# A change to a kernel

A Trainium2 kernel in raw Bass. Each change is traced through the code before it is run; then its result is given, and at the end why.

## The inputs

The reference program's inputs, by name, type and shape:

~~~text
x: float32 [6250, 512]
src: int32 [100000]
dst: int32 [100000]
L0_gnn_W_self1: float32 [512, 512]
L0_gnn_W_neigh1: float32 [512, 512]
L0_gnn_b1: float32 [512]
L0_gnn_W_self2: float32 [512, 512]
L0_gnn_W_neigh2: float32 [512, 512]
L0_gnn_b2: float32 [512]
L0_ffn_Wg: float32 [512, 8]
L0_ffn_W1: float32 [8, 512, 512]
L0_ffn_b1: float32 [8, 512]
L0_ffn_W2: float32 [8, 512, 512]
L0_ffn_b2: float32 [8, 512]
L0_ffn_gamma: float32 [8, 512]
L0_ffn_beta: float32 [8, 512]
~~~

## The kernel

This version passes the check below. Parts that the changes do not touch are left out, as marked.

~~~python
from contextlib import ExitStack
import numpy as np
import concourse.bass as bass
from concourse import mybir
F32 = mybir.dt.float32
F32R = mybir.dt.float32r
I32 = mybir.dt.int32
U32 = mybir.dt.uint32
ALU = mybir.AluOpType
ACT = mybir.ActivationFunctionType
AX = mybir.AxisListType
P = 128
N, D, E = 6250, 512, 100000
NE = 8
KC = D // P
NT = -(-N // P)
LAST = N - P
EPS = 1e-5
ST = 17
RING = 6
EB, EP = 7, 112
ET = EB * EP
ETP = ET + ST
FAR = 1.0e6
CHUNKS = {0: 6, 6: 6, 12: 5}
SELW = 3
LN_ROWS = 4
LN_CH = -(-N // (P * LN_ROWS))
WSPLIT_AT = (6, 10)
REGION = (NT + 1) * P
YT = 2 * NT + NE + 1
TQ = YT + 1
CB = 7
def start_of(g):
    return min(g * P, LAST)
def build(nc, x, src, dst, w_self1, w_neigh1, b1, w_self2, w_neigh2, b2, Wg, W1, eb1, W2, eb2, gamma, beta, out):
    xn_d = nc.dram_tensor("xn_scratch", (N, D), F32, kind="Internal").ap()
    h1_d = nc.dram_tensor("h1_scratch", (N, D), F32, kind="Internal").ap()
    x2_d = nc.dram_tensor("x2_scratch", (N, D), F32, kind="Internal").ap()
    disp_d = nc.dram_tensor("dispatch_scratch", (NE * REGION, D), F32, kind="Internal").ap()
    y_d = nc.dram_tensor("expert_out_scratch", (YT * P, D), F32, kind="Internal").ap()
    with ExitStack() as ctx:
        def sem(name):
            return ctx.enter_context(nc.semaphore(name))
        def sbc(c, name, shape, dt=F32):
            return c.enter_context(nc.sbuf_tensor(name, shape, dt))
        def sb(name, shape, dt=F32):
            return sbc(ctx, name, shape, dt)
# ... lines 49 to 52 left out
        srcT = sb("srcT", [P, ETP], I32)
# ... lines 54 to 57 left out
        zero2 = sb("zero2", [2, P], F32R)
        zero_row = sb("zero_row", [2, D], F32R)
        one2 = sb("one2", [2, P], F32R)
        ones_col = sb("ones_col", [P, 2], F32R)
# ... lines 62 to 80 left out
        wg_s = sb("wg_s", [P, KC, NE])
# ... lines 82 to 179 left out
        with ExitStack() as c4:
            c_y = sbc(c4, "c_y", [P, CB, 2, D])
            c_x = sbc(c4, "c_x", [P, CB, D])
            c_t = sbc(c4, "c_t", [P, CB, D])
            c_idx = sbc(c4, "c_idx", [P, CB, 2], I32)
        ps = ctx.enter_context(nc.psum_tensor("ps", [P, 8, 512], F32))
        agg_p, deg_p, aT_p, sT_p, dense_p, xT_p, lg_p, pre_p = (ps[:, i, :] for i in range(8))
        mxT_p, mh_p, mhT_p, my_p = (ps[:, i, :] for i in range(4))
        s_const = sem("s_const")
        s_constv = sem("s_constv")
        s_ln_in = [sem(f"s_ln_in{i}") for i in range(3)]
        s_ln_st = sem("s_ln_st")
        s_ln_mv = sem("s_ln_mv")
# ... lines 193 to 220 left out
        L = [{n: sem(f"s{l + 1}_{n}") for n in names if (n[:4] != "rdeg" if l else n not in
# ... lines 222 to 224 left out
        L_rows = [s_rows + [sem(f"s{l + 1}_rows_loop")] for l in range(2)]
# ... lines 226 to 228 left out
        M = {n: sem(f"m_{n}") for n in ("x xT xHi xLo h relu hT hHi hLo y bst mv std r b norm gam out "
# ... lines 230 to 236 left out
        CONST, CONSTV = 16, 11
        TAB_DONE = 21
        CNT_DONE = 28
        block = ctx.enter_context(nc.Block())
        def value(eng, cell, top):
            return eng.value_load(cell, min_val=0, max_val=top)
        def all_tiles(eng):
            return eng.value_load(tab_tiles[0:1, NE:NE + 1], min_val=2 * NT, max_val=YT - 1)
        def last_but_one(eng):
            return eng.value_load(tab_end[0:1, 0:1], min_val=2 * NT - 2, max_val=YT - 3)
        def weights_hi(act, n, par):
            act.wait_ge(s_raw, n * 32 + 32)
            for m in range(2):
                act.activation(wts[par][:, m, 0], w_raw[:, m], ACT.Copy).then_inc(s_whi, 1)
        def weights_lo(dve, n, par):
            for m in range(2):
                dve.wait_ge(s_whi, n * 2 + m + 1)
                dve.tensor_tensor(wts[par][:, m, 1], w_raw[:, m], wts[par][:, m, 0].bitcast(F32),
                                  ALU.subtract).then_inc(s_wlo, 1)
        def alone(eng, semaphore, v):
            eng.wait_ge(semaphore, v)
            eng.sem_inc(s_passed, 1)
        def within(v, top):
            return v if isinstance(v, int) else v.with_bounds(min_val=0, max_val=top)
        def layer(eng, step, hooks, opening=None, tail=None):
            back = max([d for fs in hooks.values() for _, d in fs] + [0])
            def tile(g):
                at = (lambda t, i: t[0:1, i:i + 1]) if isinstance(g, int) else (lambda t, i: t[0:1, bass.ds(i, 1)])
                x0 = value(eng, at(tab_extra, g), NT * ET)
                x1 = value(eng, at(tab_extra, g + 1), NT * ET)
                t0 = value(eng, at(tab_first, g), ET)
                if opening:
                    opening(g, x0 + g * ST)
                for k in range(ST + 1):
                    for f, d in hooks.get(k, []):
                        if not isinstance(g, int) or g >= d:
                            f(g - d)
                    if k < ST:
                        step(k, g, x0 + (g * ST + k), None, t0 + k)
                with eng.If_lt(eng.to_reg(x0), eng.to_reg(x1)):
                    with eng.Fori(x0, x1) as x:
                        step(ST, g, x + (g + 1) * ST, x, within(t0 + ST + (x - x0), ETP - 1))
                if tail:
                    tail(g)
            for g in range(back + 1):
                tile(g)
            with eng.Fori(back + 1, NT) as g:
                tile(g)
            for g in range(NT, NT + back):
                for k in sorted(hooks):
                    for f, d in hooks[k]:
                        if g - d < NT:
                            f(g - d)
        def ring(k):
            return k % RING if k < ST else RING - 1
        def free_at(k, i):
            if k >= ST:
                return i + RING
            if k >= RING:
                return i + 1
            return i + (RING - k + min(k - (ST % RING - 1), 0))
        def rows_at(t, n):
            return t[start_of(n):start_of(n) + P, :] if isinstance(n, int) else t[bass.ds(n * P, P), :]
        @block.sync
        def _(sp):
            def load_chunk(c):
                r0 = min(c * P * LN_ROWS, N - P * LN_ROWS)
                sp.dma_start(ln_in[c % 3][:], x[r0:r0 + P * LN_ROWS, :].rearrange("(p j) d -> p j d", p=P)) \
                    .then_inc(s_ln_in[c % 3], 16)
            def store_chunk(c):
                r0 = min(c * P * LN_ROWS, N - P * LN_ROWS)
                sp.wait_ge(s_ln_out, c + 1)
                if c == LN_CH - 1:
                    sp.wait_ge(s_xn, 16 * c)
                sp.dma_start(xn_d[r0:r0 + P * LN_ROWS, :].rearrange("(p j) d -> p j d", p=P),
                             ln_out[c % 3][:]).then_inc(s_xn, 16)
            def load_set(n, wa, wb, ba, bb):
                if not (isinstance(n, int) and n == 0):
                    sp.wait_ge(s_wset, n)
                sp.dma_start(w_raw[:, 0], wa.rearrange("(k p) n -> p k n", p=P)).then_inc(s_raw, 16)
                sp.dma_start(w_raw[:, 1], wb.rearrange("(k p) n -> p k n", p=P)).then_inc(s_raw, 16)
                for j, b in enumerate((ba, bb)):
                    sp.dma_start(bias_raw[:, j, :], b.to_broadcast([2, D])).then_inc(s_brow, 16)
# ... lines 320 to 342 left out
            for l, own, res_d, res in ((0, xn_d, h1_d, h_t), (1, h1_d, x2_d, x2_t)):
                S = L[l]
# ... lines 345 to 349 left out
                def load_tile(n):
                    if not (isinstance(n, int) and n == 0):
                        alone(sp, S["selfT"], n)
                        sp.wait_ge(S["self"], n * 16)
                    elif l == 1:
                        sp.wait_ge(L[0]["selfT"], NT)
                    sp.dma_start(self_t[:], rows_at(own, n)).then_inc(S["self"], 16)
                    if l == 1:
                        if not (isinstance(n, int) and n == 0):
                            sp.wait_ge(S["res"], n)
                            sp.wait_ge(S["xt"], n * 16)
                        sp.dma_start(x_t[:], rows_at(x, n)).then_inc(S["xt"], 16)
                def store_tile(n):
                    sp.wait_ge(S["res"], n + 1)
                    if isinstance(n, int):
                        sp.wait_ge(S["store"], 16 * n)
                    sp.dma_start(rows_at(res_d, n), res[:]).then_inc(S["store"], 16)
# ... lines 367 to 380 left out
            def load_x(q):
                row = value(sp, tab_row[0:1, q:q + 1] if isinstance(q, int) else tab_row[0:1, bass.ds(q, 1)],
                            NE * REGION - P)
                if not (isinstance(q, int) and q == 0):
                    sp.wait_ge(M["xT"], q)
                sp.dma_start(m_x[:], disp_d[bass.ds(row, P), :]).then_inc(M["x"], 16)
            def store_y(q):
                alone(sp, M["out"], q + 2)
                sp.dma_start(y_d[q * P:(q + 1) * P, :] if isinstance(q, int) else y_d[bass.ds(q * P, P), :],
                             m_y[:]).then_inc(M["store"], 16)
# ... lines 391 to 402 left out
            def combine_loads(a):
                for j in range(CB):
                    n = a * CB + j
                    if not (isinstance(a, int) and a == 0):
                        alone(sp, s_ct, n - CB + 1)
                        alone(sp, s_cx[j], 16 * a)
                    sp.dma_start(c_x[:, j, :], rows_at(x2_d, n)).then_inc(s_cx[j], 16)
            def combine_stores(a):
                for j in range(CB):
                    n = a * CB + j
                    sp.wait_ge(s_cacc, n + 1)
                    if isinstance(n, int) and n == NT - 1:
                        sp.wait_ge(s_out, 16 * n)
                    sp.dma_start(rows_at(out, n), c_t[:, j, :]).then_inc(s_out, 16)
# ... lines 417 to 425 left out
        def _(pool):
            k = [0]
            def did(ins, wait=False):
                k[0] += 1
                ins.then_inc(s_const, 1)
                if wait:
                    pool.wait_ge(s_const, k[0])
# ... lines 433 to 486 left out
            for l, rows_d in ((0, xn_d), (1, h1_d)):
                S = L[l]
# ... lines 489 to 493 left out
                    pool.iota(ti_i[:], pattern=[[0, NE], [P, NT]], base=0, channel_multiplier=0).then_inc(s_const2, 1)
                    pool.iota(tq_i[:], pattern=[[1, TQ]], base=0, channel_multiplier=0).then_inc(s_const2, 1)
                def gather(k, g, i, x, t):
                    if k in CHUNKS:
                        alone(pool, S["lo"], i + CHUNKS[k])
                        alone(pool, S["idx"], g * len(CHUNKS) + (list(CHUNKS).index(k) + 1))
                    if k == ST:
                        alone(pool, S["lo"], i + ST)
                        pool.tensor_copy(idx[:, k:k + 1], srcT[:, bass.ds(t, 1)]).then_inc(S["idxx"], 1)
                        alone(pool, S["idxx"], x + 1)
                    pool.indirect_dma_start(
                        rows[:, k, :], None, rows_d,
                        bass.IndirectOffsetOnAxis(ap=idx[:, k:k + 1], axis=0)).then_inc(L_rows[l][k], 16)
                def scatter(n):
                    alone(pool, S["posi"], n + 1)
                    for j in range(2):
                        pool.indirect_dma_start(
                            disp_d, bass.IndirectOffsetOnAxis(ap=pos_now[:, j:j + 1], axis=0),
                            xn2_t[:], None) \
                            .then_inc(S["scat"], 16)
                layer(pool, gather, {15: [(scatter, 2)]} if l == 1 else {})
            def load_expert(n, e, par):
                at = (lambda t: t[e:e + 1]) if isinstance(e, int) else (lambda t: t[bass.ds(e, 1)])
                for m, w in enumerate((W1, W2)):
                    pool.dma_start(w_raw[:, m], at(w).rearrange("a (k p) n -> p (a k) n", p=P)).then_inc(s_raw_p, 16)
                for m, b in enumerate((eb1, eb2)):
                    pool.dma_start(bias_raw[:, m, :], at(b).to_broadcast([2, D])).then_inc(s_brow_p, 16)
                affine(e, par)
            def affine(e, par):
                at = (lambda t: t[e:e + 1]) if isinstance(e, int) else (lambda t: t[bass.ds(e, 1)])
                for t, d in ((gam, gamma), (bet, beta)):
                    pool.dma_start(t[:, par], at(d).to_broadcast([P, D])).then_inc(M["aff"], 16)
            pool.wait_ge(L[1]["evac"], NT)
            pool.wait_ge(L[1]["scat"], 32 * NT)
            pool.wait_ge(s_cnt, CNT_DONE)
# ... lines 529 to 531 left out
            load_expert(3, 1, 1)
            pool.wait_ge(L[1]["dense"], NT)
            pool.wait_ge(M["aff"], 64)
            split_set(3, 1)
            qT = all_tiles(pool)
            with pool.Fori(qT, YT) as j:
                pool.dma_start(y_d[bass.ds(j * P, P), :], zrow[:]).then_inc(s_yzero, 16)
            rest = pool.value_load(tab_end[0:1, 1:2], min_val=1, max_val=YT - 2 * NT)
            alone(pool, s_yzero, rest * 16)
# ... lines 541 to 570 left out
        def _(act):
            act.wait_ge(s_const, CONST)
            def ln_sqrt(c):
                act.wait_ge(s_ln_mv, c + 1)
                act.activation(ln_std[c % 2][:], ln_mv[c % 2][:, :, 1], ACT.Sqrt, bias=eps_col[:, 0:1],
                               scale=1.0).then_inc(s_ln_std, 1)
            def ln_norm(c):
                act.wait_ge(s_ln_b, c + 1)
                if c >= 3:
                    act.wait_ge(s_xn, 16 * (c - 2))
                for j in range(LN_ROWS):
                    i = act.activation(ln_out[c % 3][:, j, :], ln_in[c % 3][:, j, :], ACT.Identity,
                                       bias=ln_b[c % 2][:, j:j + 1], scale=ln_r[c % 2][:, j:j + 1])
                i.then_inc(s_ln_out, 1)
# ... lines 585 to 592 left out
            for l in range(2):
                S = L[l]
# ... lines 595 to 597 left out
                act.activation(idx[:, 0:ST], srcT[:, bass.ds(value(act, tab_first[0:1, 0:1], ET), ST)],
                               ACT.Copy).then_inc(S["idx"], len(CHUNKS))
                first_next = [None]
                def next_tile(g, i0):
                    at = tab_first[0:1, g + 1:g + 2] if isinstance(g, int) else tab_first[0:1, bass.ds(g + 1, 1)]
                    first_next[0] = value(act, at, ET)
                def half(k, g, i, x, t):
                    act.wait_ge(L_rows[l][k], (g + (l * NT + 1)) * 16 if x is None else x * 16 + 16)
                    act.wait_ge(S["seg"], free_at(k, i))
                    act.activation(r_hi[:, ring(k), :], rows[:, k, :], ACT.Copy).then_inc(S["hi"], 1)
                    for a, w in CHUNKS.items():
                        if k == a + w - 1 and k < ST:
                            act.activation(idx[:, a:a + w], srcT[:, bass.ds(first_next[0] + a, w)],
                                           ACT.Copy).then_inc(S["idx"], 1)
                def evac(g):
                    act.wait_ge(S["node"], g + 1)
                    if l == 0:
                        act.wait_ge(S["rdeg"], g + 1)
                    act.wait_ge(S["aggT"], g)
                    act.activation(agg_s[:], agg_p, ACT.Identity,
                                   scale=rdeg[:, g:g + 1] if isinstance(g, int) else
                                   rdeg[:, bass.ds(g, 1)]).then_inc(S["evac"], 1)
                def self_hi(n):
                    act.wait_ge(S["selfT"], n + 1)
                    act.wait_ge(S["selfUsed"], n)
                    act.activation(sT[:, 0].rearrange("p k n -> p (k n)"), sT_p, ACT.Copy).then_inc(S["selfHi"], 1)
                def agg_hi(n):
                    act.wait_ge(S["aggT"], n + 1)
                    act.wait_ge(S["dense"], n)
                    act.activation(aT[:, 0].rearrange("p k n -> p (k n)"), aT_p, ACT.Copy).then_inc(S["aggHi"], 1)
                def relu(n):
                    act.wait_ge(S["dense"], n + 1)
                    act.wait_ge(S["store"], n * 16)
                    act.activation(h_t[:], dense_p, ACT.Relu).then_inc(S["res"], 1)
                def sqrt2(n):
                    act.wait_ge(S["mv"], n + 1)
                    act.activation(std[:], mv[:, 1:2], ACT.Sqrt, bias=eps_col[:, 0:1],
                                   scale=1.0).then_inc(S["std"], 1)
                def norm2(n):
                    act.wait_ge(S["nmr"], n + 1)
                    act.wait_ge(S["scat"], n * 32)
                    act.wait_ge(S["xT"], n)
                    act.activation(xn2_t[:], x2_t[:], ACT.Identity, bias=nmr[:, 0:1],
                                   scale=rstd[:, 0:1]).then_inc(S["xn2"], 1)
                def xT_copy(n):
                    act.wait_ge(S["xT"], n + 1)
                    act.wait_ge(S["logit"], n)
                    act.activation(xT[:].rearrange("p k n -> p (k n)"), xT_p, ACT.Copy).then_inc(S["xTc"], 1)
                hooks = {2: [(evac, 1)], 4: [(agg_hi, 1)], 11: [(self_hi, 0)]}
                if l == 0:
                    hooks[10] = [(relu, 1)]
                else:
                    hooks.update({12: [(sqrt2, 1)], 15: [(norm2, 1)], 17: [(xT_copy, 1)]})
                layer(act, half, hooks, opening=next_tile)
            def x_hi(q):
                act.wait_ge(M["xT"], q + 1)
                act.wait_ge(M["h"], q)
                act.activation(m_xT[:, 0].rearrange("p k n -> p (k n)"), mxT_p, ACT.Copy).then_inc(M["xHi"], 1)
            def h_hi(q):
                act.wait_ge(M["hT"], q + 1)
                act.wait_ge(M["y"], q + 1)
                act.activation(m_hT[:, 0].rearrange("p k n -> p (k n)"), mhT_p, ACT.Copy).then_inc(M["hHi"], 1)
            def m_relu(q):
                act.wait_ge(M["h"], q + 1)
                act.wait_ge(M["hT"], q)
                act.activation(m_h[:], mh_p, ACT.Relu).then_inc(M["relu"], 1)
            def m_norm(q):
                act.wait_ge(M["mv"], q + 1)
                act.activation(m_std[:], m_mv[:, 1:2], ACT.Sqrt, bias=eps_col[:, 0:1],
                               scale=1.0).then_inc(M["std"], 1)
                act.wait_ge(M["b"], q + 1)
                act.wait_ge(M["gam"], q)
                act.activation(m_n[:], my_p, ACT.Identity, bias=m_b[:, 0:1],
                               scale=m_r[:, 0:1]).then_inc(M["norm"], 1)
# ... lines 672 to 674 left out
            def tile_m(q):
                if not isinstance(q, int) or q >= 1:
                    h_hi(q - 1)
                if not isinstance(q, int) or q >= 2:
                    m_norm(q - 2)
                m_relu(q)
                x_hi(q + 1)
# ... lines 682 to 692 left out
        def _(dve):
            kv = [0]
            def didv(ins, wait=False):
                kv[0] += 1
                ins.then_inc(s_constv, 1)
                if wait:
                    dve.wait_ge(s_constv, kv[0])
# ... lines 700 to 713 left out
            def t(ins, wait=True):
                kt[0] += 1
                ins.then_inc(s_tab, 1)
                if wait:
                    dve.wait_ge(s_tab, kt[0])
            def ln_stats(c):
                dve.wait_ge(s_ln_in[c % 3], 16 * (c // 3 + 1))
                for j in range(LN_ROWS):
                    i = dve.bn_stats(ln_bst[c % 2][:, j, :], ln_in[c % 3][:, j, :])
                i.then_inc(s_ln_st, 1)
                dve.wait_ge(s_ln_st, c + 1)
                if c >= 2:
                    dve.wait_ge(s_ln_out, c - 1)
                for j in range(LN_ROWS):
                    i = dve.bn_aggr(ln_mv[c % 2][:, j, :], ln_bst[c % 2][:, j, :])
                i.then_inc(s_ln_mv, 1)
            def ln_scale(c):
                dve.wait_ge(s_ln_std, c + 1)
                if c >= 2:
                    dve.wait_ge(s_ln_out, c - 1)
                dve.reciprocal(ln_r[c % 2][:], ln_std[c % 2][:]).then_inc(s_ln_r, 1)
                dve.wait_ge(s_ln_r, c + 1)
                dve.scalar_tensor_tensor(out=ln_b[c % 2][:], in0=ln_mv[c % 2][:, :, 0], scalar=-1.0,
                                         in1=ln_r[c % 2][:], op0=ALU.mult, op1=ALU.mult).then_inc(s_ln_b, 1)
# ... lines 738 to 780 left out
            for l in range(2):
                S = L[l]
# ... lines 783 to 797 left out
                dve.sem_inc(S["lo"], ST)
                def tile_iota(g, i0):
                    dve.wait_ge(S["lo"], i0 + ST)
                    dve.tensor_scalar(iota_g[:], iota[:], start_col[:, bass.ds(g, 1)], None,
                                      ALU.add).then_inc(S["iota"], 1)
                    dve.wait_ge(S["iota"], g + 1)
                def other_half(k, g, i, x, t):
                    if k % SELW == 0 or k == ST:
                        w = min(SELW, ST - k) if k < ST else 1
                        a = ring(k)
                        dve.wait_ge(S["seg"], free_at(k + w - 1, i + (w - 1)))
                        dve.tensor_tensor(
                            sel[:, a:a + w, :], iota_g[:].unsqueeze(1).to_broadcast([P, w, P]),
                            dstT[:, bass.ds(t, w)].unsqueeze(2).to_broadcast([P, w, P]), ALU.is_equal)
                    dve.wait_ge(L_rows[l][k], (g + (l * NT + 1)) * 16 if x is None else x * 16 + 16)
                    dve.wait_ge(S["hi"], i + 1)
                    dve.tensor_tensor(r_lo[:, ring(k), :], rows[:, k, :], r_hi[:, ring(k), :].bitcast(F32),
                                      ALU.subtract).then_inc(S["lo"], 1)
                def degree(g):
                    dve.wait_ge(S["node"], g + 1)
                    dve.tensor_scalar(deg_m[:], deg_p[:, 0:1], 1.0, None, ALU.max).then_inc(S["rdeg0"], 1)
                    dve.wait_ge(S["rdeg0"], g + 1)
                    dve.reciprocal(rdeg[:, g:g + 1] if isinstance(g, int) else rdeg[:, bass.ds(g, 1)],
                                   deg_m[:]).then_inc(S["rdeg"], 1)
                def self_lo(n):
                    dve.wait_ge(S["selfHi"], n + 1)
                    dve.tensor_tensor(sT[:, 1].rearrange("p k n -> p (k n)"), sT_p,
                                      sT[:, 0].rearrange("p k n -> p (k n)").bitcast(F32),
                                      ALU.subtract).then_inc(S["selfLo"], 1)
                def agg_lo(n):
                    dve.wait_ge(S["aggHi"], n + 1)
                    dve.tensor_tensor(aT[:, 1].rearrange("p k n -> p (k n)"), aT_p,
                                      aT[:, 0].rearrange("p k n -> p (k n)").bitcast(F32),
                                      ALU.subtract).then_inc(S["aggLo"], 1)
                def residual(n):
                    dve.wait_ge(S["dense"], n + 1)
                    dve.wait_ge(S["xt"], n * 16 + 16)
                    dve.wait_ge(S["store"], n * 16)
                    dve.wait_ge(S["xn2"], n)
                    dve.scalar_tensor_tensor(out=x2_t[:], in0=dense_p, scalar=0.0, in1=x_t[:], op0=ALU.max,
                                             op1=ALU.add).then_inc(S["res"], 1)
                    dve.wait_ge(S["res"], n + 1)
                    dve.bn_stats(bst[:], x2_t[:]).then_inc(S["bst"], 1)
                    alone(dve, S["bst"], n + 1)
                    dve.bn_aggr(mv[:], bst[:]).then_inc(S["mv"], 1)
                def scales(n):
                    dve.wait_ge(S["std"], n + 1)
                    dve.reciprocal(rstd[:], std[:]).then_inc(S["rstd"], 1)
                    dve.wait_ge(S["rstd"], n + 1)
                    dve.scalar_tensor_tensor(out=nmr[:], in0=mv[:, 0:1], scalar=-1.0, in1=rstd[:],
                                             op0=ALU.mult, op1=ALU.mult).then_inc(S["nmr"], 1)
                def top_two(n):
                    one = (lambda a: a[:, :, n:n + 1]) if isinstance(n, int) else (lambda a: a[:, :, bass.ds(n, 1)])
                    dve.wait_ge(S["logit"], n + 1)
                    dve.tensor_copy(lg[:], lg_p[:, 0:NE]).then_inc(S["lg"], 1)
                    alone(dve, S["lg"], n + 1)
                    dve.max(mx8[:], lg[:]).then_inc(S["mx"], 1)
                    alone(dve, S["mx"], n + 1)
                    dve.max_index(ix8[:], mx8[:], lg[:]).then_inc(S["ix"], 1)
                    dve.tensor_copy(one(top2[:]), mx8[:, 0:2].unsqueeze(2))
                    dve.wait_ge(S["ix"], n + 1)
                    dve.tensor_copy(e01[:], ix8[:, 0:2]).then_inc(S["e01"], 1)
                    dve.wait_ge(S["e01"], n + 1)
                    for j in range(2):
                        dve.tensor_scalar(mask[:, j, :], iota[:, 0:NE], e01[:, j:j + 1], None,
                                          ALU.is_equal).then_inc(S[f"m{j}"], 1)
                    dve.wait_ge(S["m1"], n + 1)
                    dve.tensor_tensor(mask_s[:], mask[:, 0, :], mask[:, 1, :], ALU.add).then_inc(S["msum"], 1)
                def places(n):
                    dve.wait_ge(S["pref"], n + 1)
                    dve.tensor_tensor(place[:], run[:], pre_p[:, 0:NE], ALU.add).then_inc(S["place"], 1)
                    dve.wait_ge(S["place"], n + 1)
                    dve.tensor_tensor(run[:], run[:], pre_p[:, NE:2 * NE], ALU.add).then_inc(S["run"], 1)
                    dve.tensor_tensor(prod[:], mask[:], place[:].unsqueeze(1).to_broadcast([P, 2, NE]),
                                      ALU.mult).then_inc(S["prod"], 1)
                    dve.wait_ge(S["prod"], n + 1)
                    pf = posf[:, n, :] if isinstance(n, int) else posf[:, bass.ds(n, 1), :].rearrange("p a j -> p (a j)")
                    dve.tensor_reduce(out=pf, in_=prod[:], axis=AX.X, op=ALU.add).then_inc(S["pos"], 1)
                    dve.wait_ge(S["pos"], n + 1)
                    alone(dve, S["scat"], n * 32)
                    dve.tensor_copy(pos_now[:], pf).then_inc(S["posi"], 1)
                hooks = {4: [(agg_lo, 1)], 12: [(self_lo, 0)]}
                if l == 0:
                    hooks[1] = [(degree, 1)]
                else:
                    hooks.update({10: [(residual, 1)], 12: [(self_lo, 0), (scales, 1)], 2: [(top_two, 2)],
                                  6: [(places, 2)]})
                layer(dve, other_half, hooks, opening=tile_iota)
            kc = [0]
            def cstep(ins):
                kc[0] += 1
                ins.then_inc(s_cnt, 1)
                dve.wait_ge(s_cnt, kc[0])
# ... lines 891 to 931 left out
            def x_lo(q):
                dve.wait_ge(M["xHi"], q + 1)
                dve.tensor_tensor(m_xT[:, 1].rearrange("p k n -> p (k n)"), mxT_p,
                                  m_xT[:, 0].rearrange("p k n -> p (k n)").bitcast(F32),
                                  ALU.subtract).then_inc(M["xLo"], 1)
            def h_lo(q):
                dve.wait_ge(M["hHi"], q + 1)
                dve.tensor_tensor(m_hT[:, 1].rearrange("p k n -> p (k n)"), mhT_p,
                                  m_hT[:, 0].rearrange("p k n -> p (k n)").bitcast(F32),
                                  ALU.subtract).then_inc(M["hLo"], 1)
            def m_stats(q):
                dve.wait_ge(M["y"], q + 2)
                dve.bn_stats(m_bst[:], my_p).then_inc(M["bst"], 1)
                alone(dve, M["bst"], q + 1)
                dve.bn_aggr(m_mv[:], m_bst[:]).then_inc(M["mv"], 1)
            def m_scales(q):
                dve.wait_ge(M["std"], q + 1)
                dve.reciprocal(m_r[:], m_std[:]).then_inc(M["r"], 1)
                dve.wait_ge(M["r"], q + 1)
                dve.scalar_tensor_tensor(out=m_b[:], in0=m_mv[:, 0:1], scalar=-1.0, in1=m_r[:],
                                         op0=ALU.mult, op1=ALU.mult).then_inc(M["b"], 1)
            def m_affine(q, par, sets):
                alone(dve, s_wset, sets)
                at = lambda t: t[:, bass.ds(par, 1), :].rearrange("p a d -> p (a d)")
                dve.wait_ge(M["norm"], q + 1)
                dve.tensor_tensor(m_ng[:], m_n[:], at(gam), ALU.mult).then_inc(M["gam"], 1)
                dve.wait_ge(M["gam"], q + 1)
                dve.wait_ge(M["store"], q * 16)
                dve.tensor_tensor(m_y[:], m_ng[:], at(bet), ALU.add).then_inc(M["out"], 1)
            def of_tile(eng, table, q, top):
                return value(eng, table[0:1, q:q + 1] if isinstance(q, int) else table[0:1, bass.ds(q, 1)], top)
# ... lines 963 to 965 left out
            def tile_m(q):
                if not isinstance(q, int) or q >= 2:
                    par = of_tile(dve, tab_par, q - 2, 1)
                    sets = of_tile(dve, tab_set, q - 2, NE + 3)
                    m_stats(q - 2)
                if not isinstance(q, int) or q >= 1:
                    h_lo(q - 1)
                if not isinstance(q, int) or q >= 2:
                    m_scales(q - 2)
                    m_affine(q - 2, par, sets)
                x_lo(q + 1)
# ... lines 977 to 1014 left out
        def _(pe):
            pe.wait_ge(s_const, CONST)
            pe.wait_ge(s_tab, 11)
            pe.transpose(ps[0:NT, 4, 0:EP], first_c[:], ident[0:EP, 0:EP])
            pe.transpose(ps[0:NT, 4, P:P + EP], end_c[:], ident[0:EP, 0:EP]).then_inc(s_tabT, 1)
            for j in range(2):
                for b in range(EB):
# ... lines 1022 to 1028 left out
            def product(out_ap, w, lhs, chunks, stop):
                for k in chunks:
                    for a, b in ((0, 0), (1, 0), (0, 1)):
                        i = pe.matmul(out_ap, lhs[:, a, k, :], w[:, b, k, :], start=False,
                                      stop=stop and k == chunks[-1] and (a, b) == (0, 1))
                return i
            pe.wait_ge(s_tab, TAB_DONE)
            for l in range(2):
                S = L[l]
                pe.sem_inc(S["seg"], RING)
                def opening(g, i0):
                    pe.wait_ge(S["evac"], g)
                    pe.matmul(agg_p, zero2[:], zero_row[:], start=True, stop=False)
                    if l == 0:
                        pe.matmul(deg_p[:, 0:2], zero2[:], zero_row[:, 0:2], start=True, stop=False)
                def sums(k, g, i, x, t):
                    a = ring(k)
                    pe.wait_ge(S["lo"], i + (1 + ST))
                    if l == 0:
                        pe.matmul(deg_p[:, 0:2], sel[:, a, :], ones_col[:], start=False, stop=False)
                    pe.matmul(agg_p, sel[:, a, :], r_hi[:, a, :], start=False, stop=False)
                    pe.matmul(agg_p, sel[:, a, :], r_lo[:, a, :], start=False, stop=False).then_inc(S["seg"], 1)
                def closing(g):
                    if l == 0:
                        pe.matmul(deg_p[:, 0:2], zero2[:], zero_row[:, 0:2], start=False, stop=True)
                    pe.matmul(agg_p, zero2[:], zero_row[:], start=False, stop=True).then_inc(S["node"], 1)
                def self_t_t(n):
                    pe.wait_ge(S["self"], n * 16 + 16)
                    pe.wait_ge(S["selfLo"], n)
                    for k in range(KC):
                        i = pe.transpose(sT_p[:, k * P:(k + 1) * P], self_t[:, k * P:(k + 1) * P], ident[:])
                    i.then_inc(S["selfT"], 1)
                def agg_t(n):
                    pe.wait_ge(S["evac"], n + 1)
                    pe.wait_ge(S["aggLo"], n)
                    for k in range(KC):
                        i = pe.transpose(aT_p[:, k * P:(k + 1) * P], agg_s[:, k * P:(k + 1) * P], ident[:])
                    i.then_inc(S["aggT"], 1)
                def dense(k):
                    def step(n):
                        if k == 0:
                            pe.wait_ge(S["res"], n)
                            pe.wait_ge(s_wset, l + 1)
                            pe.matmul(dense_p, one2[:], bias[l][:, 0, :], start=True, stop=False)
                            pe.wait_ge(S["selfLo"], n + 1)
                        if k == KC:
                            pe.wait_ge(S["aggLo"], n + 1)
                        i = product(dense_p, wts[l][:, 1 - k // KC], sT if k < KC else aT, (k % KC,), k == 2 * KC - 1)
                        if k == KC - 1:
                            i.then_inc(S["selfUsed"], 1)
                        if k == 2 * KC - 1:
                            i.then_inc(S["dense"], 1)
                    return step
                def xT_t(n):
                    pe.wait_ge(S["xn2"], n + 1)
                    pe.wait_ge(S["xTc"], n)
                    for k in range(KC):
                        i = pe.transpose(xT_p[:, k * P:(k + 1) * P], xn2_t[:, k * P:(k + 1) * P], ident[:])
                    i.then_inc(S["xT"], 1)
                def logits(n):
                    pe.wait_ge(S["xTc"], n + 1)
                    pe.wait_ge(s_wg, 16)
                    pe.wait_ge(S["lg"], n)
                    for k in range(KC):
                        i = pe.matmul(lg_p[:, 0:NE], xT[:, k, :], wg_s[:, k, :], start=k == 0, stop=k == KC - 1)
                    i.then_inc(S["logit"], 1)
                def prefix(n):
                    pe.wait_ge(S["msum"], n + 1)
                    pe.wait_ge(S["run"], n)
                    pe.matmul(pre_p[:, 0:NE], upper[:], mask_s[:], start=True, stop=True)
                    pe.matmul(pre_p[:, NE:2 * NE], onesq[:], mask_s[:], start=True, stop=True).then_inc(S["pref"], 1)
                hooks = {k + 1: [(dense(k), 1)] for k in range(2 * KC)}
                hooks[0] = [(agg_t, 1)]
                hooks[9] = [(self_t_t, 0)]
                if l == 1:
                    hooks[3].append((prefix, 2))
                    hooks.update({14: [(xT_t, 1)], 17: [(logits, 1)]})
                layer(pe, sums, hooks, opening=opening, tail=closing)
            def x_t_m(q):
                pe.wait_ge(M["x"], q * 16 + 16)
                pe.wait_ge(M["xLo"], q)
                for k in range(KC):
                    i = pe.transpose(mxT_p[:, k * P:(k + 1) * P], m_x[:, k * P:(k + 1) * P], ident[:])
                i.then_inc(M["xT"], 1)
            def mm1(q, w):
                pe.wait_ge(M["relu"], q)
                pe.matmul(mh_p, one2[:], w[1][:, 0, :], start=True, stop=False)
                pe.wait_ge(M["xLo"], q + 1)
                product(mh_p, w[0][:, 0], m_xT, range(KC), True).then_inc(M["h"], 1)
            def h_t_m(q):
                pe.wait_ge(M["relu"], q + 1)
                pe.wait_ge(M["hLo"], q)
                for k in range(KC):
                    i = pe.transpose(mhT_p[:, k * P:(k + 1) * P], m_h[:, k * P:(k + 1) * P], ident[:])
                i.then_inc(M["hT"], 1)
            def mm2(q, w):
                pe.wait_ge(M["norm"], q)
                pe.matmul(my_p, one2[:], w[1][:, 1, :], start=True, stop=False)
                pe.wait_ge(M["hLo"], q + 1)
                product(my_p, w[0][:, 1], m_hT, range(KC), True).then_inc(M["y"], 1)
            def of_tile(table, q, top):
                return value(pe, table[0:1, q:q + 1] if isinstance(q, int) else table[0:1, bass.ds(q, 1)], top)
            def weights_of(q):
                par = of_tile(tab_par, q, 1)
                return wts_all[:, bass.ds(par * 2, 2)], bias_all[:, bass.ds(par * 2, 2)]
# ... lines 1134 to 1137 left out
            def tile_m(q):
                sets, w = of_tile(tab_set, q, NE + 3), weights_of(q)
                if not isinstance(q, int) or q >= 1:
                    w_before = weights_of(q - 1)
                    h_t_m(q - 1)
                pe.wait_ge(s_wset, sets)
                mm1(q, w)
                x_t_m(q + 1)
                if not isinstance(q, int) or q >= 1:
                    mm2(q - 1, w_before)
# ... lines 1148 to 1155 left out
_INS = ['x', 'src', 'dst', 'L0_gnn_W_self1', 'L0_gnn_W_neigh1', 'L0_gnn_b1', 'L0_gnn_W_self2', 'L0_gnn_W_neigh2',
        'L0_gnn_b2', 'L0_ffn_Wg', 'L0_ffn_W1', 'L0_ffn_b1', 'L0_ffn_W2', 'L0_ffn_b2', 'L0_ffn_gamma', 'L0_ffn_beta']
def kernel(**inputs):
# ... lines 1159 to 1162 left out
    for name in _INS:
        a = np.ascontiguousarray(inputs[name])
        arrays[f"in_{name}"] = a
        args.append(nc.dram_tensor(f"in_{name}", a.shape, mybir.dt.from_np(a.dtype), kind="ExternalInput").ap())
    args.append(nc.dram_tensor("out_0", (N, D), F32, kind="ExternalOutput").ap())
# ... lines 1168 to 1171 left out
~~~

## The check

Each version is built for the chip and then run in the instruction-level simulator with its race detector on. The run must end, and the outputs must be finite and agree with the reference within bounds. A version can fail by a data race, a semaphore race, a deadlock, NaN or inf, wrong values, a read of memory that it has not written, or a refusal by the build. The simulator fills memory that was never written with NaN and refuses most reads of bytes that still belong to an earlier tile.

## Change 1, to the kernel above

~~~diff
--- before.py
+++ after.py
@@ -183,7 +183,13 @@
             c_t = sbc(c4, "c_t", [P, CB, D])
             c_idx = sbc(c4, "c_idx", [P, CB, 2], I32)
         ps = ctx.enter_context(nc.psum_tensor("ps", [P, 8, 512], F32))
-        agg_p, deg_p, aT_p, sT_p, dense_p, xT_p, lg_p, pre_p = (ps[:, i, :] for i in range(8))
+        aT_p, sT_p, dense_p, xT_p = (ps[:, i, :] for i in range(2, 6))
+        lg_p, pre_p = ps[:, 7, 0:NE], ps[:, 7, 64:64 + 2 * NE]
+        def agg_of(g):
+            return ps[:, g % 2, :] if isinstance(g, int) else \
+                ps[:, bass.ds(g % 2, 1), :].rearrange("p a d -> p (a d)")
+        def deg_of(g):
+            return ps[:, 7, (g % 2) * 2:(g % 2) * 2 + 2] if isinstance(g, int) else ps[:, 7, bass.ds((g % 2) * 2, 2)]
         mxT_p, mh_p, mhT_p, my_p = (ps[:, i, :] for i in range(4))
         s_const = sem("s_const")
         s_constv = sem("s_constv")
@@ -274,8 +280,10 @@
                     if k < ST:
                         step(k, g, x0 + (g * ST + k), None, t0 + k)
                 with eng.If_lt(eng.to_reg(x0), eng.to_reg(x1)):
-                    with eng.Fori(x0, x1) as x:
-                        step(ST, g, x + (g + 1) * ST, x, within(t0 + ST + (x - x0), ETP - 1))
+                    step(ST, g, x0 + (g + 1) * ST, x0, within(t0 + ST, ETP - 1))
+                with eng.If_lt(eng.to_reg(x0 + 1), eng.to_reg(x1)):
+                    with eng.Fori(x0 + 1, x1) as x:
+                        step(ST + 1, g, x + (g + 1) * ST, x, within(t0 + ST + (x - x0), ETP - 1))
                 if tail:
                     tail(g)
             for g in range(back + 1):
@@ -290,7 +298,7 @@
         def ring(k):
             return k % RING if k < ST else RING - 1
         def free_at(k, i):
-            if k >= ST:
+            if k > ST:
                 return i + RING
             if k >= RING:
                 return i + 1
@@ -497,13 +505,14 @@
                     if k in CHUNKS:
                         alone(pool, S["lo"], i + CHUNKS[k])
                         alone(pool, S["idx"], g * len(CHUNKS) + (list(CHUNKS).index(k) + 1))
-                    if k == ST:
-                        alone(pool, S["lo"], i + ST)
-                        pool.tensor_copy(idx[:, k:k + 1], srcT[:, bass.ds(t, 1)]).then_inc(S["idxx"], 1)
+                    slot = min(k, ST)
+                    if k >= ST:
+                        alone(pool, S["lo"], i if k == ST else i + ST)
+                        pool.tensor_copy(idx[:, ST:ST + 1], srcT[:, bass.ds(t, 1)]).then_inc(S["idxx"], 1)
                         alone(pool, S["idxx"], x + 1)
                     pool.indirect_dma_start(
-                        rows[:, k, :], None, rows_d,
-                        bass.IndirectOffsetOnAxis(ap=idx[:, k:k + 1], axis=0)).then_inc(L_rows[l][k], 16)
+                        rows[:, slot, :], None, rows_d,
+                        bass.IndirectOffsetOnAxis(ap=idx[:, slot:slot + 1], axis=0)).then_inc(L_rows[l][slot], 16)
                 def scatter(n):
                     alone(pool, S["posi"], n + 1)
                     for j in range(2):
@@ -511,7 +520,7 @@
                             disp_d, bass.IndirectOffsetOnAxis(ap=pos_now[:, j:j + 1], axis=0),
                             xn2_t[:], None) \
                             .then_inc(S["scat"], 16)
-                layer(pool, gather, {15: [(scatter, 2)]} if l == 1 else {})
+                layer(pool, gather, {2: [(scatter, 3)]} if l == 1 else {})
             def load_expert(n, e, par):
                 at = (lambda t: t[e:e + 1]) if isinstance(e, int) else (lambda t: t[bass.ds(e, 1)])
                 for m, w in enumerate((W1, W2)):
@@ -602,9 +611,9 @@
                     at = tab_first[0:1, g + 1:g + 2] if isinstance(g, int) else tab_first[0:1, bass.ds(g + 1, 1)]
                     first_next[0] = value(act, at, ET)
                 def half(k, g, i, x, t):
-                    act.wait_ge(L_rows[l][k], (g + (l * NT + 1)) * 16 if x is None else x * 16 + 16)
+                    act.wait_ge(L_rows[l][min(k, ST)], (g + (l * NT + 1)) * 16 if x is None else x * 16 + 16)
                     act.wait_ge(S["seg"], free_at(k, i))
-                    act.activation(r_hi[:, ring(k), :], rows[:, k, :], ACT.Copy).then_inc(S["hi"], 1)
+                    act.activation(r_hi[:, ring(k), :], rows[:, min(k, ST), :], ACT.Copy).then_inc(S["hi"], 1)
                     for a, w in CHUNKS.items():
                         if k == a + w - 1 and k < ST:
                             act.activation(idx[:, a:a + w], srcT[:, bass.ds(first_next[0] + a, w)],
@@ -614,7 +623,7 @@
                     if l == 0:
                         act.wait_ge(S["rdeg"], g + 1)
                     act.wait_ge(S["aggT"], g)
-                    act.activation(agg_s[:], agg_p, ACT.Identity,
+                    act.activation(agg_s[:], agg_of(g), ACT.Identity,
                                    scale=rdeg[:, g:g + 1] if isinstance(g, int) else
                                    rdeg[:, bass.ds(g, 1)]).then_inc(S["evac"], 1)
                 def self_hi(n):
@@ -643,11 +652,11 @@
                     act.wait_ge(S["xT"], n + 1)
                     act.wait_ge(S["logit"], n)
                     act.activation(xT[:].rearrange("p k n -> p (k n)"), xT_p, ACT.Copy).then_inc(S["xTc"], 1)
-                hooks = {2: [(evac, 1)], 4: [(agg_hi, 1)], 11: [(self_hi, 0)]}
+                hooks = {3: [(evac, 1)], 6: [(agg_hi, 1)], 15: [(self_hi, 0)]}
                 if l == 0:
-                    hooks[10] = [(relu, 1)]
+                    hooks[17] = [(relu, 1)]
                 else:
-                    hooks.update({12: [(sqrt2, 1)], 15: [(norm2, 1)], 17: [(xT_copy, 1)]})
+                    hooks.update({2: [(sqrt2, 2)], 4: [(norm2, 2)], 8: [(xT_copy, 2)]})
                 layer(act, half, hooks, opening=next_tile)
             def x_hi(q):
                 act.wait_ge(M["xT"], q + 1)
@@ -802,20 +811,20 @@
                                       ALU.add).then_inc(S["iota"], 1)
                     dve.wait_ge(S["iota"], g + 1)
                 def other_half(k, g, i, x, t):
-                    if k % SELW == 0 or k == ST:
-                        w = min(SELW, ST - k) if k < ST else 1
+                    if k % SELW == 0 or k >= ST:
+                        w = max(min(SELW, ST - k), 1)
                         a = ring(k)
                         dve.wait_ge(S["seg"], free_at(k + w - 1, i + (w - 1)))
                         dve.tensor_tensor(
                             sel[:, a:a + w, :], iota_g[:].unsqueeze(1).to_broadcast([P, w, P]),
                             dstT[:, bass.ds(t, w)].unsqueeze(2).to_broadcast([P, w, P]), ALU.is_equal)
-                    dve.wait_ge(L_rows[l][k], (g + (l * NT + 1)) * 16 if x is None else x * 16 + 16)
+                    dve.wait_ge(L_rows[l][min(k, ST)], (g + (l * NT + 1)) * 16 if x is None else x * 16 + 16)
                     dve.wait_ge(S["hi"], i + 1)
-                    dve.tensor_tensor(r_lo[:, ring(k), :], rows[:, k, :], r_hi[:, ring(k), :].bitcast(F32),
+                    dve.tensor_tensor(r_lo[:, ring(k), :], rows[:, min(k, ST), :], r_hi[:, ring(k), :].bitcast(F32),
                                       ALU.subtract).then_inc(S["lo"], 1)
                 def degree(g):
                     dve.wait_ge(S["node"], g + 1)
-                    dve.tensor_scalar(deg_m[:], deg_p[:, 0:1], 1.0, None, ALU.max).then_inc(S["rdeg0"], 1)
+                    dve.tensor_scalar(deg_m[:], deg_of(g)[:, 0:1], 1.0, None, ALU.max).then_inc(S["rdeg0"], 1)
                     dve.wait_ge(S["rdeg0"], g + 1)
                     dve.reciprocal(rdeg[:, g:g + 1] if isinstance(g, int) else rdeg[:, bass.ds(g, 1)],
                                    deg_m[:]).then_inc(S["rdeg"], 1)
@@ -849,7 +858,7 @@
                 def top_two(n):
                     one = (lambda a: a[:, :, n:n + 1]) if isinstance(n, int) else (lambda a: a[:, :, bass.ds(n, 1)])
                     dve.wait_ge(S["logit"], n + 1)
-                    dve.tensor_copy(lg[:], lg_p[:, 0:NE]).then_inc(S["lg"], 1)
+                    dve.tensor_copy(lg[:], lg_p).then_inc(S["lg"], 1)
                     alone(dve, S["lg"], n + 1)
                     dve.max(mx8[:], lg[:]).then_inc(S["mx"], 1)
                     alone(dve, S["mx"], n + 1)
@@ -876,12 +885,11 @@
                     dve.wait_ge(S["pos"], n + 1)
                     alone(dve, S["scat"], n * 32)
                     dve.tensor_copy(pos_now[:], pf).then_inc(S["posi"], 1)
-                hooks = {4: [(agg_lo, 1)], 12: [(self_lo, 0)]}
+                hooks = {6: [(agg_lo, 1)], 15: [(self_lo, 0)]}
                 if l == 0:
-                    hooks[1] = [(degree, 1)]
+                    hooks[2] = [(degree, 1)]
                 else:
-                    hooks.update({10: [(residual, 1)], 12: [(self_lo, 0), (scales, 1)], 2: [(top_two, 2)],
-                                  6: [(places, 2)]})
+                    hooks.update({16: [(residual, 1)], 2: [(scales, 2)], 11: [(top_two, 2)], 14: [(places, 2)]})
                 layer(dve, other_half, hooks, opening=tile_iota)
             kc = [0]
             def cstep(ins):
@@ -1037,21 +1045,22 @@
                 S = L[l]
                 pe.sem_inc(S["seg"], RING)
                 def opening(g, i0):
-                    pe.wait_ge(S["evac"], g)
-                    pe.matmul(agg_p, zero2[:], zero_row[:], start=True, stop=False)
+                    if not (isinstance(g, int) and g < 2):
+                        pe.wait_ge(S["evac"], g - 1)
+                    pe.matmul(agg_of(g), zero2[:], zero_row[:], start=True, stop=False)
                     if l == 0:
-                        pe.matmul(deg_p[:, 0:2], zero2[:], zero_row[:, 0:2], start=True, stop=False)
+                        pe.matmul(deg_of(g), zero2[:], zero_row[:, 0:2], start=True, stop=False)
                 def sums(k, g, i, x, t):
                     a = ring(k)
                     pe.wait_ge(S["lo"], i + (1 + ST))
                     if l == 0:
-                        pe.matmul(deg_p[:, 0:2], sel[:, a, :], ones_col[:], start=False, stop=False)
-                    pe.matmul(agg_p, sel[:, a, :], r_hi[:, a, :], start=False, stop=False)
-                    pe.matmul(agg_p, sel[:, a, :], r_lo[:, a, :], start=False, stop=False).then_inc(S["seg"], 1)
+                        pe.matmul(deg_of(g), sel[:, a, :], ones_col[:], start=False, stop=False)
+                    pe.matmul(agg_of(g), sel[:, a, :], r_hi[:, a, :], start=False, stop=False)
+                    pe.matmul(agg_of(g), sel[:, a, :], r_lo[:, a, :], start=False, stop=False).then_inc(S["seg"], 1)
                 def closing(g):
                     if l == 0:
-                        pe.matmul(deg_p[:, 0:2], zero2[:], zero_row[:, 0:2], start=False, stop=True)
-                    pe.matmul(agg_p, zero2[:], zero_row[:], start=False, stop=True).then_inc(S["node"], 1)
+                        pe.matmul(deg_of(g), zero2[:], zero_row[:, 0:2], start=False, stop=True)
+                    pe.matmul(agg_of(g), zero2[:], zero_row[:], start=False, stop=True).then_inc(S["node"], 1)
                 def self_t_t(n):
                     pe.wait_ge(S["self"], n * 16 + 16)
                     pe.wait_ge(S["selfLo"], n)
@@ -1090,19 +1099,18 @@
                     pe.wait_ge(s_wg, 16)
                     pe.wait_ge(S["lg"], n)
                     for k in range(KC):
-                        i = pe.matmul(lg_p[:, 0:NE], xT[:, k, :], wg_s[:, k, :], start=k == 0, stop=k == KC - 1)
+                        i = pe.matmul(lg_p, xT[:, k, :], wg_s[:, k, :], start=k == 0, stop=k == KC - 1)
                     i.then_inc(S["logit"], 1)
                 def prefix(n):
                     pe.wait_ge(S["msum"], n + 1)
                     pe.wait_ge(S["run"], n)
                     pe.matmul(pre_p[:, 0:NE], upper[:], mask_s[:], start=True, stop=True)
                     pe.matmul(pre_p[:, NE:2 * NE], onesq[:], mask_s[:], start=True, stop=True).then_inc(S["pref"], 1)
-                hooks = {k + 1: [(dense(k), 1)] for k in range(2 * KC)}
-                hooks[0] = [(agg_t, 1)]
-                hooks[9] = [(self_t_t, 0)]
+                hooks = {2 * k: [(dense(k), 1)] for k in range(2 * KC)}
+                hooks[3] = [(agg_t, 1)]
+                hooks[13] = [(self_t_t, 0)]
                 if l == 1:
-                    hooks[3].append((prefix, 2))
-                    hooks.update({14: [(xT_t, 1)], 17: [(logits, 1)]})
+                    hooks.update({5: [(xT_t, 2)], 9: [(logits, 2)], 11: [(prefix, 2)]})
                 layer(pe, sums, hooks, opening=opening, tail=closing)
             def x_t_m(q):
                 pe.wait_ge(M["x"], q * 16 + 16)
~~~

### Trace

1. The hunks in order.
- PSUM map: `agg_of(g)` alternates banks 0 and 1. `deg_of(g)` takes bank 7, columns 0:2 or 2:4. `lg_p` is bank 7 columns 0:8, `pre_p` bank 7 columns 64:80. Banks 2 to 5 keep aT, sT, dense, xT.
- `layer`: the first extra chunk is peeled as step `ST` (17), and the loop runs `ST + 1` from `x0 + 1`.
- `free_at`: the `i + RING` case now needs `k > ST`.
- `gather`: `slot = min(k, ST)`, and the first extra waits `S["lo"]` at `i`. The scatter hook moves to 2 with lag 3.
- ACT: `half` indexes with `min(k, ST)`, `evac` reads `agg_of(g)`, hooks move.
- DVE: `other_half` does likewise, `degree` reads `deg_of(g)`, `top_two` reads `lg_p`, hooks move.
- PE: `opening` waits `evac` at `g - 1` from g = 2. The sums and closing use the new accumulators, and hooks move.

2. Does the peeled extra overwrite ring slot 5 too early? `ring(17)` is 5, whose previous user is k = 11, index i-6. `seg` starts at 6, and `free_at(17, i)` is i+1, so i-5 sums have finished, index i-6 included. At k = 18 the previous user is i-1, and i+6 asks for i sums. For k = 5 of the next tile the last extra is index i-6, and `i + 1` again asks for i-5. The ring closes.

3. Does the first extra overwrite `rows[:, 17]` or `idx[:, 17]` too early? `lo` starts at ST, so `lo >= i` means i-17 subtractions, every step before this tile. An earlier extra lies at index i-18 or lower and has been consumed, and its gather has landed. Later extras wait `i + ST`, all previous steps. `idxx` is waited at x+1, one per extra, x0 included. Row waits `x*16+16` still count one slot. This holds.

4. Is the aggregate's double buffer ordered? For g = 2, PE waits `evac >= 1`, so bank 0 has been read for tile 0. For g = 3 it waits 2, freeing bank 1. The last tile, g = 48, waits 47, so tile 46 has left bank 0. On leaving layer 0, `agg_t(48)` waits `evac >= 49` before layer 1 opens bank 0. Ints 0 and 1 need no wait within a layer. This holds.

5. Do the moved hooks wait in a circle in layer 0? In tile n+1, DVE hook 2 `degree(n)` needs `node` n+1 from PE's tail of n. ACT hook 3 `evac(n)` needs `rdeg`, PE hook 3 needs `evac`, ACT and DVE hook 6 give aggHi and aggLo, and PE hook 8 `dense(4)` uses aggLo. PE hook 14 signals `dense`, and ACT hook 17 runs relu. Self: PE 13, ACT 15, DVE 15, used by PE at hook 0 of the next tile, while `selfUsed` comes at PE hook 6. Every edge runs forward.

6. And in layer 1? Residual(n) is at 16 of tile n+1, waiting `xn2` n from ACT hook 4 of that tile. In tile n+2: sqrt2 and scales at 2, norm2 at 4, xT_t at 5, xT_copy at 8, logits at 9, top_two at 11, prefix at 11 waiting `msum`, places at 14. Norm2(n) needs scatter(n-1), which Pool issues at hook 2 of tile n+2 after `posi` n from places(n-1) at 14 of tile n+1. All gathers of tile n+1 are issued before that. The drain passes NT, NT+1 and, on Pool, NT+2 cover the last lags. No cycle is found.

7. Is bank 7 safe in layer 1? Logits(n) writes it at PE hook 9 of tile n+2. Before that `sums(8)` waited for the DVE step 8 of tile n+2, which DVE issues after places(n-1) has read `pre_p`: its later `pos_now` copy depends on that read. `lg` n is waited too. Prefix(n) waits `msum`, which follows the copy out of `lg_p`; places waits `pref`. The start=True clears hit only groups already finished. Layer 1 closes.

8. Is bank 7 safe in layer 0? The old `opening` waited `evac >= g`, and `evac(g-1)` waits `rdeg`, so no degree matmul of tile g could begin before DVE had read the degree of tile g-1. The new wait is `evac >= g - 1`, one tile looser.
Take tile 0 into tile 1. PE runs `closing(0)`, whose last matmul raises `node` to 1. `opening(1)` has no wait, since `g < 2`. It writes bank 0+1 for the aggregate, then `pe.matmul(deg_of(1), ..., start=True)` on bank 7, columns 2:4, all 128 partitions.
DVE has issued steps 0 and 1 of tile 1 and sits in `degree(0)` on `node >= 1`. It then runs `dve.tensor_scalar(deg_m[:], deg_of(0)[:, 0:1], ...)`, a read of bank 7, column 0, all quadrants.

9. Does anything order that read against PE's writes? DVE's wait covers only PE up to closing(0). PE's next `lo` waits are for steps 0 and 1 of tile 1, which DVE issues before `degree(0)`, so they give no order after it. Only `sums(2)` waits for a step issued after degree. Thus `opening(1)` and the degree matmuls of `sums(0)` and `sums(1)` are unordered with the read, and `node` releases the DVE just as PE goes on to those writes. In a middle tile, g = 20, PE waits `evac >= 19`, which says tile 18 was evacuated, so `degree(19)` is just as free. The same holds at g = 48.

10. Do disjoint columns save it? The columns alternate, so no bytes are overwritten, and `deg_of(g+2)` follows `evac(g)` and thus the read. The Trainium skill's PSUM page states, however, that a TensorE write and a VectorE read in the same bank and the same 32-partition quadrant collide even at disjoint columns, and that the hardware does not stall. Both sides here span all four quadrants. Its rule is to guard by bank and quadrant, not by address. The suspicion stands.

11. The start=True of `deg_of(1)` clears bits across bank 7, including columns 0:2. Tile 0's degree group is closed by then, so its data stays; the values would be right without the collision. `g % 2` on a loop register inside `bass.ds` rests on the builder; nothing printed settles it. Lines in `tables`, `tables2`, `combine`, `combine_gathers`, `split_set` and `kernel` are left out, and no fault is assumed there.

12. Weighing: ring, rows, aggregate banks and hook order close. The fault met first is the bank 7 conflict at the first tile boundary of layer 0, PE writing `deg_of(1)` while DVE reads `deg_of(0)`, repeated at each boundary. The forecast is a PSUM bank conflict reported as a race; the remaining chance of a pass lies in a detector that compares bytes only.

Verdict before the run: it fails with a data race (chance of passing: 23 in 100).

### Result

The version failed with a data race.

~~~text
PsumBankConflict: PSUM bank conflict (core 0): PE WRITE(ps) and the earlier DVE READ(ps) both use PSUM bank 7, partitions 0-31, and nothing orders them: the earlier instruction is DVE instruction #196 and engine PE is only synchronized with DVE instructions through #191.
Prior Instruction I-4862 : DVE TensorScalarPtr wait:S[s1_node]>=1 out=[dt.float32@deg_m_set:[[1, 128], [1, 1]]] in=[dt.float32@ps_set+3584:[[4096, 128], [1, 1]], 1] op0=AluOpType.max reverse0=False op1=AluOpType.bypass reverse1=False apply_transpose=False is_tensor_scalar_addr=False is_scalar_tensor_tensor=False is_tensor_tensor_scan=False negate_second_output=False  update:S[s1_rdeg0]++1
Current Instruction I-7352 :  PE Matmult out=[dt.float32@ps_set+3586:[[4096, 128], [1, 2]]] in=[dt.float32r@zero_row_set:[[512, 2], [1, 2]], dt.float32r@zero2_set:[[128, 2], [1, 128]]] start_tensor_calc=True stop_tensor_calc=False tile_size=(32, 128) tile_position=(0, 0) 
~~~

## Trying a fix

Steps 8 to 10 found it: I-7352 is `opening(1)` writing `deg_of(1)` in bank 7, I-4862 `degree(0)` reading there; PE knows DVE only through #191, the read is #196. Alternate degree buffers need separate banks; bank 6 is free, bank 7 idle in layer 0.

~~~diff
--- before.py
+++ after.py
@@ -190,5 +190,6 @@
                 ps[:, bass.ds(g % 2, 1), :].rearrange("p a d -> p (a d)")
         def deg_of(g):
-            return ps[:, 7, (g % 2) * 2:(g % 2) * 2 + 2] if isinstance(g, int) else ps[:, 7, bass.ds((g % 2) * 2, 2)]
+            return ps[:, 6 + g % 2, 0:2] if isinstance(g, int) else \
+                ps[:, bass.ds(g % 2 + 6, 1), :].rearrange("p a d -> p (a d)")[:, 0:2]
         mxT_p, mh_p, mhT_p, my_p = (ps[:, i, :] for i in range(4))
         s_const = sem("s_const")
~~~

Adjacent tiles now use different banks. Reuse after two tiles waits `evac >= g - 1`, whose evacuation waited for `rdeg`, so the older read is ordered. Logits and prefixes use bank 7 only in layer 1, after all degrees. The risks are the register expression `g % 2 + 6` in the bank index, a left-out use of bank 6, and a later fault that this conflict hid. The printed waits otherwise close, so a pass is likelier than not. Chance of passing: 82 in 100.

The patched version passed the check.

The pass confirms that no bank conflict is reported with neighbouring tiles' degrees in banks 6 and 7; it was not run on a chip. The patch cures the fault, adds no wait and keeps the overlap; it takes up the spare bank 6. "bank 6 is free" guessed at left-out lines. "bank 7 idle in layer 0" is false: both degree buffers were in use there; only the logits and prefixes leave it alone until layer 1. "Alternate degree buffers need separate banks" is too strict: a wait of PE for `rdeg` at `g` before the first matmul into `deg_of(g)` would order the read too, at the price of a wait.

## Why change 1 failed

Two engines conflict on one PSUM bank and quadrant even at disjoint columns, by the Trainium skill's PSUM page. Before the change `pe.wait_ge(S["evac"], g)` protected these lines, since `evac` waits `rdeg`, which follows the degree read.

A chip would be harmed if the accesses overlap: the page reports `PSUM_COLLISION` and wrong data for colliding readers (not run here).

The trace in hindsight. The forecast was right. Steps 8 to 10 decided it: the loosened wait, the sums that give no order in time, and the bank rule.

Step 7 is false for the drain: "`sums(8)` waited for the DVE step 8 of tile n+2". For n = 47 and 48, tiles 49 and 50 run hooks only. There the order comes through `nmr`: `scales(n)` follows `places(n-1)` on DVE, then `norm2`, `xT_t`, `xT_copy`, `logits`.

Step 8 says `opening(1)` "writes bank 0+1"; `agg_of(1)` is bank 1 alone.

The failing run settles step 12's doubt about a detector that compares bytes only. It stopped at the first boundary, so the repeat at later ones was not shown. Step 11 leaves `g % 2` on a register to the builder; the patched version, which uses it too, built and passed.

To carry over. When a PSUM accumulator is double-buffered and its reuse wait is loosened by one tile, check that the two buffers share no bank in the same quadrant wherever PE may write one while VectorE or ScalarE accesses the other, or that a wait orders the two accesses; separate columns of one bank and quadrant still conflict.
